# A change to a kernel

A Trainium2 kernel in raw Bass. Each change is traced through the code before it is run; then its result is given, and at the end why.

## The inputs

The reference program's inputs, by name, type and shape:

~~~text
L0_attn_emb: float32 [4, 1024, 128]
L0_attn_Wa_w: float32 [8, 128, 128]
L0_attn_Wa_b: float32 [8, 128]
L0_attn_Wb_w: float32 [8, 128, 128]
L0_attn_Wb_b: float32 [8, 128]
L0_attn_C_w: float32 [8, 128, 128]
L0_attn_C_b: float32 [8, 128]
L0_attn_D_w: float32 [128, 128]
L0_attn_D_b: float32 [128]
L0_attn_Wout_w: float32 [128, 128]
L0_attn_Wout_b: float32 [128]
L0_attn_hn_g: float32 [8, 128]
L0_attn_hn_b: float32 [8, 128]
L0_attn_head_w: float32 [8]
L0_attn_ffn1_w: float32 [512, 128]
L0_attn_ffn1_b: float32 [512]
L0_attn_ffn2_w: float32 [128, 512]
L0_attn_ffn2_b: float32 [128]
L0_attn_proj_w: float32 [128, 128]
L0_attn_proj_b: float32 [128]
L0_attn_norm_g: float32 [128]
L0_attn_norm_b: float32 [128]
L0_ffn_Wfc_s: float32 [128, 512]
L0_ffn_bfc_s: float32 [512]
L0_ffn_Wproj_s: float32 [512, 128]
L0_ffn_bproj_s: float32 [128]
L0_ffn_Wr: float32 [128, 8]
L0_ffn_Wfc: float32 [8, 128, 512]
L0_ffn_bfc: float32 [8, 512]
L0_ffn_Wproj: float32 [8, 512, 128]
L0_ffn_bproj: float32 [8, 128]
L1_attn_Wq: float32 [128, 128]
L1_attn_bq: float32 [128]
L1_attn_Wk: float32 [128, 128]
L1_attn_bk: float32 [128]
L1_attn_Wv: float32 [128, 128]
L1_attn_bv: float32 [128]
L1_attn_Wo: float32 [128, 128]
L1_attn_bo: float32 [128]
L1_ffn_W1: float32 [512, 128]
L1_ffn_b1: float32 [512]
L1_ffn_W2: float32 [128, 512]
L1_ffn_b2: float32 [128]
~~~

## The kernel

This version passes the check below. Parts that the changes do not touch are left out, as marked.

~~~python
from contextlib import ExitStack
import concourse.bass as bass
from concourse import mybir
F32 = mybir.dt.float32
F32R = mybir.dt.float32r
F16 = mybir.dt.float16
U32 = mybir.dt.uint32
I32 = mybir.dt.int32
ACT = mybir.ActivationFunctionType
ALU = mybir.AluOpType
AX_X = mybir.AxisListType.X
P = 128
EPS = 1e-5
class Steps:
    def __init__(self, eng, sem, apart):
        self.apart = apart
        self.eng, self.sem, self.total, self.turn, self.n = eng, sem, 0, 0, 0
    def done(self, ins):
        ins.then_inc(self.sem, 1)
        self.n += 1
    def wait(self):
        self.eng.wait_ge(self.sem, self.total + self.turn + self.n)
    def link(self, ins):
        self.done(ins)
        self.wait()
# ... lines 26 to 29 left out
        self.total, self.n, self.turn, self.per = self.total + self.n, 0, turn * per, per
    def leave(self, turns):
        assert self.n == self.per
        self.total, self.turn, self.n = self.total + turns * self.per, 0, 0
# ... lines 34 to 38 left out
    def at(self, name, n, m=None):
        if m is None:
            return self.sems[name], self.run * self.totals[name] + n
        return self.sems[name][m], self.run * self.totals[name][m] + n
def macaron_kernel(nc, t):
    E = P
    TOKENS, _ = t["x"].shape
    BATCHES = 4
    TB = 4
    TW = TB * P
    TILES = TOKENS // TW
    BLOCKS = TOKENS // P
    MLPS = t["w_mlp"].shape[0]
    EXPERTS = MLPS - 1
    HC = t["w_mlp"].shape[2] // (2 * P)
    NH = t["wa"].shape[1]
# ... lines 55 to 57 left out
    TOP = 2
    assert TW * TILES == TOKENS and SEQ == 2 * TW
    ROWS = TOKENS
    LISTED = TOP * TOKENS // TW + EXPERTS - 1
    with ExitStack() as ctx:
        def sb(name, shape, dt=F32):
            return ctx.enter_context(nc.sbuf_tensor(name, shape, dt))
        def sem(name):
            return ctx.enter_context(nc.semaphore(name))
        bank = [ctx.enter_context(nc.psum_tensor(f"bank{n}", [P, TW], F32)) for n in range(8)]
        xs = nc.dram_tensor("xs", [TOKENS, E], F32, kind="Internal").ap()
# ... lines 69 to 75 stand in the diff
        stage = got[:].rearrange("p a k b e -> p a (k b e)")
        spare_all = sb("spare_all", [P, 8, TW])
# ... lines 78 to 88 left out
        at = [0]
# ... lines 90 to 92 left out
        b_up, b_dn, wroute, ba, bb, cb, db = col(MLPS * HC), col(MLPS), col(EXPERTS), col(NH), col(NH), col(NH), col(1)
# ... lines 94 to 102 left out
        wz = sb("wz", [P, NH, P])
# ... lines 104 to 108 left out
        not_first = sb("not_first", [P, EXPERTS, BLOCKS])
        free_row = sb("free_row", [P, 1])
        token_no = sb("token_no", [P, BLOCKS])
        before = sb("before", [P, P])
# ... lines 113 to 115 left out
        stats = sb("stats", [P, TB, 6])
        mv = sb("mv", [P, TB, 2])
# ... lines 118 to 124 stand in the diff
        hid_lo = sb("hid_lo", [P, 2 * HC, TW], F32R)
        xh = sb("xh", [P, 2, TW], F32R)
        xl = sb("xl", [P, 2, TW], F32R)
        x_hi, x_lo = xh[:, 0], xl[:, 0]
        acc = sb("acc", [P, TW])
        part = sb("part", [P, TW])
        gate_b = sb("gate_b", [P, 2, TW])
        c_dma = sem("weights_loaded")
        x_dma = [sem(f"x_loaded_{n}") for n in range(3)]
        const_ready = sem("const_ready")
        phase_done = sem("phase_done")
        stored = sem("stored")
        dve_steps_sem, pool_steps_sem, act_steps_sem = sem("dve_step"), sem("pool_step"), sem("act_step")
        waits_apart = sem("waits_apart")
        setup_pe, setup_dve = sem("setup_pe"), sem("setup_dve")
        cols_dma, early_dma = sem("cols_loaded"), sem("setup_weights_loaded")
# ... lines 141 to 143 left out
        def turn(pe, out, src):
            for b in range(TB):
                ins = nc.tensor.transpose(out[:, b * P:(b + 1) * P], src(b), ident[:])
            return ins
        def blk(ap, b):
            return ap[:, b * P:(b + 1) * P]
        xn_all = spare_all[:].rearrange("p a (b e) -> p (a b) e", b=TB)
        XIN, YOUT = 4, 4
        xin = spare_all[:, 0:XIN].rearrange("p a (b e) -> p a b e", b=TB)
        y_out = spare_all[:, XIN:XIN + YOUT]
        y_f = [acc[:], part[:]]
        mv_all = sb("mv_all", [P, BLOCKS, 2])
# ... lines 156 to 170 stand in the diff
        marks_lo = sb("marks_lo", [P, 2, TB, P], F16)
        marks_hi = sb("marks_hi", [P, 2, TB, COLUMNS], F16)
# ... lines 173 to 179 left out
        begins = sb("begins", [P, EXPERTS])
        past = sb("past", [P, LISTED, EXPERTS])
        expert_of = sb("expert_of", [P, LISTED])
        is_of = sb("is_of", [P, LISTED, EXPERTS])
        tab_f = sb("tab_f", [P, LISTED])
        tab = sb("tab", [P, LISTED], I32)
# ... lines 186 to 197 stand in the diff
        moe_totals = dict(
# ... lines 199 to 205 stand in the diff
        FETCHED, FETCHED_WIDE = 2, 6
        moe_totals["fetched"] = [16 * TOP * TB * TILES // FETCHED] * FETCHED + [0] * (FETCHED_WIDE - FETCHED)
        moe_sems = {k: [sem(f"moe_{k}_{m}") for m in range(len(n))] if isinstance(n, list) else sem(f"moe_{k}")
# ... lines 209 to 231 stand in the diff
                if i >= 2:
                    pe.wait_ge(*s.at("xT_ready", i - 1))
                turn(pe, bank[5 - i % 2], lambda b: xn_all[:, i * TB + b]).then_inc(s["turned"], 1)
            def find_logits(i):
# ... lines 236 to 242 stand in the diff
                nc.tensor.matmul(bank[6][:, 0:BLOCKS * EXPERTS], every_r[:], picks_r[:], start=True, stop=True, skip_group_check=True)
                nc.tensor.matmul(bank[6][:, BLOCKS * EXPERTS:], before_r[:], picks_r[:], start=True, stop=True, skip_group_check=True)\
                    .then_inc(s["places_in"], 1)
            def add_marks(u):
                pe.wait_ge(*s.at("marked", u + 1))
                for m in range(TB):
# ... lines 249 to 287 stand in the diff
                    pe.wait_ge(*s.at("finished", k))
                if k == 0:
                    pe.wait_ge(*s.at("xT_ready", TILES))
                turn(pe, bank[5], lambda b: blk(y_f[k % 2], b)).then_inc(s["back_in"], 1)
            def step(n):
# ... lines 293 to 315 stand in the diff
                    add_marks(n - FIRST_MARKS - 1)
# ... lines 317 to 326 stand in the diff
                    act.wait_ge(*s.at("back_in", k - 1))
# ... lines 328 to 352 stand in the diff
                k, c = n // HC, n % HC
                if c == 0 and 2 <= k < TILES + 2:
# ... lines 355 to 378 stand in the diff
            g.iota(block_no[:], [[1, LISTED], [0, EXPERTS]], base=0, channel_multiplier=0,
                   allow_small_or_imprecise_dtypes=True).then_inc(const_ready, 1)
            g.iota(token_no[:, BLOCKS // 2:], [[P, BLOCKS // 2]], base=1, channel_multiplier=1,
                   allow_small_or_imprecise_dtypes=True).then_inc(const_ready, 1)
            g.iota(free_row[:], [[0, 1]], base=-TOKENS // 2, channel_multiplier=TOKENS // P,
                   allow_small_or_imprecise_dtypes=True).then_inc(const_ready, 1)
            steps.link(g.memset(not_first[:], 1.0))
            g.memset(not_first[:, :, 0:1], 0.0).then_inc(const_ready, 1)
        def moe_pool(pool, steps, s, first):
# ... lines 388 to 392 left out
                g.tensor_tensor(rstd_all[:, tile], ve_all[:, tile], neg_half[:, 0:TB], ALU.pow).then_inc(s["rstd_ready"], 1)
            def fetch_rows(j):
# ... lines 395 to 401 stand in the diff
                                         in_offset=bass.IndirectOffsetOnAxis(ap=list_row[:, n:n + 1], axis=0))\
                        .then_inc(s["xin_in"][j % XIN], 16)
            for i in range(TILES):
                find_rstd(i)
            if first:
# ... lines 407 to 414 left out
        def moe_fetch(pool, s, i, part_no, ring):
            k, b = part_no // TB, part_no % TB
            if part_no == 0:
                if i == 0:
                    pool.wait_ge(*s.at("spots_ready", 1))
                    for m in range(YOUT):
                        pool.wait_ge(*s.at("y_stored", 16 * len(range(m, LISTED, YOUT)), m))
# ... lines 422 to 427 left out
        def moe_combine(dve, steps, s, i, ring):
            v = nc.vector
            dve.wait_ge(*s.at("fetched", 16 * TOP * TB * (i // ring + 1), i % ring))
# ... lines 431 to 436 left out
        def moe_dve(dve, steps, s, first):
# ... lines 438 to 447 left out
            def normalize(i):
                dve.wait_ge(*s.at("rstd_ready", i + 1))
                for n in range(i * TB, (i + 1) * TB):
                    ins = v.tensor_scalar(xn_all[:, n], X[:, n], mv_all[:, n, 0:1], rstd_all[:, n:n + 1], ALU.subtract, ALU.mult)
                ins.then_inc(s["xn_ready"], 1)
            def route():
                by_token = bank[2][:, 0:BLOCKS * EXPERTS].rearrange("p (n e) -> p n e", e=EXPERTS)
                of_rank = lambda a: a.unsqueeze(2).broadcast_to([P, BLOCKS, EXPERTS])
# ... lines 456 to 469 stand in the diff
            def find_spots():
                W = BLOCKS * EXPERTS
# ... lines 472 to 489 stand in the diff
                steps.link(v.scalar_tensor_tensor(spot_lo[:], spot_hi[:], -float(P), spot_f[:], ALU.mult, ALU.add))
                v.tensor_copy(y_slots[:].rearrange("p k n -> p (k n)"), spot_f[:]).then_inc(s["spots_ready"], 1)
# ... lines 492 to 508 left out
            def find_experts():
# ... lines 510 to 515 left out
                v.tensor_copy(tab[:], tab_f[:]).then_inc(s["table_ready"], 1)
            def find_biases():
# ... lines 518 to 524 left out
                v.tensor_reduce(b_dn_of[:], past[:], AX_X, ALU.add).then_inc(s["table_ready"], 1)
            def find_gains():
                dve.wait_ge(*s.at("tanh_ready", 1))
                v.tensor_scalar(gain_of[:, 0], half_tanh[:], 0.25, 0.25, ALU.mult, ALU.add)
# ... lines 529 to 541 stand in the diff
                if hi_by_dve(n):
                    steps.link(v.tensor_copy(hid_hi[:, q], hid[:, n % HC]))
                v.tensor_tensor(hid_lo[:, q], hid[:, n % HC], hid_hi[:, q].bitcast(F32), ALU.subtract).then_inc(s["lo_done"], 1)
            def evict(k):
                dve.wait_ge(*s.at("down_done", (k + 1) * HC))
                if k >= 2:
                    dve.wait_ge(*s.at("back_in", k - 1))
                if k == TILES:
                    dve.wait_ge(*s.at("table_ready", 2))
                v.tensor_scalar(y_f[k % 2], bank[3 + k % 2][:], b_dn_of[:, k - TILES:k - TILES + 1], None, ALU.add)\
                    .then_inc(s["evicted"], 1)
# ... lines 553 to 561 left out
                    v.tensor_copy(y_out[:, j % YOUT], bank[5][:]).then_inc(s["finished"], 1)
            def step(n):
# ... lines 564 to 572 stand in the diff
                if first and c == 3:
                    setup_dve_at(dve, steps, k - TILES - 2)
                if n == 2 * TILES + 2 * HC:
                    find_gains()
# ... lines 577 to 579 left out
            if first:
                dve.wait_ge(x_dma[1], 16)
            find_stats(1)
# ... lines 583 to 613 stand in the diff
                    find_experts()
                if n == ROWS_AT + 2:
                    find_biases()
            dve.wait_ge(*s.at("finished", NBLK))
            dve.sem_inc(phase_done, 1)
        def store_xn(sp, s, i):
            sp.wait_ge(*s.at("xn_ready", i + 1))
            sp.dma_start(xs[i * TW:(i + 1) * TW].rearrange("(b p) e -> p b e", p=P), xn_all[:, i * TB:(i + 1) * TB])\
                .then_inc(s["xn_stored"], 16)
        def moe_sp(sp, s, first):
            if not first:
                for i in range(TILES):
                    store_xn(sp, s, i)
# ... lines 627 to 633 stand in the diff
                e = sp.value_load(tab[0:1, j:j + 1], min_val=0, max_val=EXPERTS - 1)
                sp.dma_start(wr[:, j % WRING, 0].rearrange("p l n -> p (l n)").bitcast(F32),
                             wq[bass.ds(e, 1), 0].rearrange("a p n -> p (a n)")).then_inc(s["up_in"][j % WRING], 16)
            def load_dn(j):
                if j >= WRING:
                    sp.wait_ge(*s.at("down_done", (TILES + j - WRING + 1) * HC))
                e = sp.value_load(tab[0:1, j:j + 1], min_val=0, max_val=EXPERTS - 1)
                sp.dma_start(wr[:, j % WRING, 1].rearrange("p l n -> p (l n)").bitcast(F32),
                             wq[bass.ds(e, 1), 1].rearrange("a p n -> p (a n)")).then_inc(s["dn_in"][j % WRING], 16)
            def store_y(j):
                sp.wait_ge(*s.at("finished", TILES + j + 1))
# ... lines 645 to 661 left out
        tern = sb("tern", [P, HC * P])
        t_r = sb("t_r", [P, 2, HC * P], F32R)
        def setup_pe_at(pe, piece):
            if piece == 1:
                pe.wait_ge(setup_dve, 1)
                nc.tensor.matmul(bank[6][:, 0:P], head_bias[:].broadcast_to([P, P]), wout, start=True, stop=True).then_inc(setup_pe, 1)
# ... lines 668 to 676 left out
        def setup_dve_at(dve, steps, piece):
# ... lines 678 to 693 left out
            if piece in (2, 3):
                q = piece - 2
                dve.wait_ge(setup_pe, 2 + q)
                half = wz[:, 4 * q:4 * q + 4].rearrange("p h e -> p (h e)")
                v.tensor_tensor(half, half, bank[6][:], ALU.subtract).then_inc(setup_dve, 1)
            if piece == 4:
# ... lines 700 to 705 left out
                v.tensor_reduce(mags2[:, 1:2], scratch, AX_X, ALU.add).then_inc(setup_dve, 1)
# ... lines 707 to 745 left out
        def mix_sems():
            return {k: sem(f"mix_{k}") for k in (
# ... lines 748 to 759 left out
        def mix_pe(pe, s):
            def take_tile(i):
                pe.wait_ge(s["xn_ready"], i + 1)
# ... lines 763 to 769 left out
            def by_token(row, src, w):
# ... lines 771 to 805 left out
            def base(i):
# ... lines 807 to 827 left out
            def down(i, n):
                if n == 0:
                    pe.wait_ge(s["f1_out"], (i + 1) * HC)
                for c in (2 * n, 2 * n + 1):
                    ins = nc.tensor.matmul(bank[7][:], f2[:, c], gelu_sb[:, c], start=(c == 0), stop=(c == HC - 1))
                if n == 1:
                    ins.then_inc(s["f2_in"], 1)
# ... lines 835 to 1005 left out
        def mix_dve(dve, steps, s, moe):
# ... lines 1007 to 1026 left out
            def rest_of_x(i):
                dve.wait_ge(s["x_hi_ready"], i + 1)
                v.tensor_tensor(xl[:, i % 2], bank[7][:], xh[:, i % 2].bitcast(F32), ALU.subtract).then_inc(s["x_lo_ready"], 1)
# ... lines 1030 to 1053 left out
            def scan_head(q):
# ... lines 1055 to 1058 left out
                first = no_carry[:, 0:1] if i % 2 == 0 else carry[:, h:h + 1]
# ... lines 1060 to 1096 left out
                v.tensor_tensor(parts[1], w, parts[0].bitcast(F32), ALU.subtract).then_inc(s["w_lo_ready"], 1)
# ... lines 1098 to 1135 left out
        def tile_at(beat, lag):
            i, rest = divmod(beat - lag, TB)
# ... lines 1138 to 1173 left out
        def l1_pe(pe, s):
            def take(i, n, out):
                pe.wait_ge(s["xn_ready"][n], i + 1)
                turn(pe, out, lambda b: ln_xn[n][:, b]).then_inc(s["xn_turned"][n], 1)
# ... lines 1178 to 1219 left out
            def by_token(out, w, row, src):
# ... lines 1221 to 1304 left out
        def l1_act(act, s):
# ... lines 1306 to 1333 left out
            def keep_projection(i, k):
                act.wait_ge(s["proj_in"], 4 * i + k + 1)
                src = bank[(4, 6)[k % 2]][:]
# ... lines 1337 to 1425 left out
        def l1_dve(dve, steps, s, moe):
# ... lines 1427 to 1436 left out
            def rest_of_hidden(i):
                for c in range(HC):
                    dve.wait_ge(s["up_out"][0], i * HC + c + 1)
                    v.tensor_tensor(hid_parts[1][:, c], ff_hid[0][c], hid_parts[0][:, c].bitcast(F32), ALU.subtract)\
                        .then_inc(s["lo_done"], 1)
            def rest_of_x(i, n):
                dve.wait_ge(s["x_hi"][n], i + 1)
                v.tensor_tensor(ff_lo[n], bank[ff_turn_bank[n]][:], ff_hi[n].bitcast(F32), ALU.subtract).then_inc(s["x_lo"][n], 1)
# ... lines 1445 to 1449 left out
            def read_out(g):
# ... lines 1451 to 1465 left out
                v.tensor_reduce(y_tok[:, b].rearrange("t (h f) -> t h f", h=2), qz[:].rearrange("t h (f n) -> t h f n", n=HD),
                                AX_X, ALU.add).then_inc(s["y_ready"], 1)
# ... lines 1468 to 1512 left out
        def l1_sp(sp, s):
            x_out = t["out"].rearrange("(n p) d -> p n d", p=P)
            for i in range(TILES):
                sp.wait_ge(s["tile_done"][2], i + 1)
                sp.dma_start(x_out[:, i * TB:(i + 1) * TB], X[:, i * TB:(i + 1) * TB]).then_inc(stored, 16)
            sp.wait_ge(stored, 16 * TILES)
# ... lines 1519 to 1521 left out
        block = ctx.enter_context(nc.Block())
        CONSTS_FIRST, CONSTS = 9, 14
# ... lines 1524 to 1542 stand in the diff
            for dst, name in early_loads:
# ... lines 1544 to 1552 stand in the diff
            moe_sp(sp, moe_s[0], True)
            sp.wait_ge(phase_done, 2)
            moe_sp(sp, moe_s[1], False)
            l1_sp(sp, l1_s)
        @block.gpsimd
        def _(pool):
# ... lines 1559 to 1562 left out
            g.affine_select(ident[:], ident[:], [[-1, P]], ALU.not_equal, 1.0, base=0, channel_multiplier=1).then_inc(const_ready, 1)
# ... lines 1564 to 1574 left out
            g.affine_select(before[:], every[:], [[1, P]], ALU.is_ge, 0.0, base=-1, channel_multiplier=-1).then_inc(const_ready, 1)
# ... lines 1576 to 1619 left out
def kernel(**inputs):
# ... lines 1621 to 1624 left out
    HC, W = a["L0_ffn_Wfc_s"].shape[1] // P, P
# ... lines 1626 to 1634 left out
        "w_mlp": np.concatenate([mlps(ffn("Wfc_s"), ffn("Wfc")), chunked(mlps(ffn("Wproj_s"), ffn("Wproj"))).transpose(0, 2, 1, 3)
                                 .reshape(-1, P, HC * W)], 2),
# ... lines 1637 to 1652 left out
~~~

## The check

Each version is built for the chip and then run in the instruction-level simulator with its race detector on. The run must end, and the outputs must be finite and agree with the reference within bounds. A version can fail by a data race, a semaphore race, a deadlock, NaN or inf, wrong values, a read of memory that it has not written, or a refusal by the build. The simulator fills memory that was never written with NaN and refuses most reads of bytes that still belong to an earlier tile.

## Change 1, to the kernel above

~~~diff
--- before.py
+++ after.py
@@ -69,7 +69,7 @@
         ys = nc.dram_tensor("ys", [LISTED * TW, E], F32, kind="Internal").ap()
         wq = nc.dram_tensor("wq", [EXPERTS, 2, P, 2 * HC * P], F32, kind="Internal").ap()
         X = sb("X", [P, BLOCKS, E])
-        ws = sb("ws", [P, 2, 2, HC * P], F32R)
+        w_shared = sb("w_shared", [P, 2, HC * P])
         WRING = 3
         wr = sb("wr", [P, WRING, 2, 2, HC * P], F32R)
         got = sb("got", [P, 2, TOP, TB, E])
@@ -118,7 +118,7 @@
         var_eps = sb("var_eps", [P, TB])
         rstd = sb("rstd", [P, TB])
         xn = sb("xn", [P, TB, E])
-        xT_all = sb("xT", [P, 2, TW])
+        xT_all = sb("xT", [P, TILES, TW])
         xT = xT_all[:, 0]
         hid = sb("hid", [P, HC, TW])
         hid_hi = sb("hid_hi", [P, 2 * HC, TW], F32R)
@@ -156,15 +156,17 @@
         ve_all = sb("ve_all", [P, BLOCKS])
         rstd_all = sb("rstd_all", [P, BLOCKS])
         top, top_at = (sb(k, [P, TOP, BLOCKS]) for k in ("top", "top_at"))
-        equal, ranked, rest = (sb(k, [P, BLOCKS, EXPERTS]) for k in ("equal", "ranked", "rest"))
+        for_while = [a.rearrange("p (n e) -> p n e", e=EXPERTS) for w in (gate_b[:].rearrange("p k n -> p (k n)"), wz[:].rearrange("p h n -> p (h n)"))
+                     for a in (w[:, q * BLOCKS * EXPERTS:(q + 1) * BLOCKS * EXPERTS] for q in range(4))]
+        equal, ranked, rest = for_while[0], for_while[1], for_while[4]
+        at_place = gate_b[:, 1].rearrange("p (k n e) -> p k n e", k=TOP, e=EXPERTS)
         lead = sb("lead", [P, BLOCKS])
         half_tanh = sb("half_tanh", [P, BLOCKS])
         gain_of = sb("gain_of", [P, TOP, BLOCKS])
         pick = sb("pick", [P, TOP, BLOCKS, EXPERTS])
         picks_r = sb("picks_r", [P, BLOCKS * EXPERTS], F32R)
-        newly, upto, base = (sb(k, [P, EXPERTS, BLOCKS]) for k in ("newly", "upto", "base"))
+        newly, upto, base = (a.rearrange("p n e -> p (n e)").rearrange("p (e n) -> p e n", e=EXPERTS) for a in for_while[5:])
         place = sb("place", [P, BLOCKS, EXPERTS])
-        at_place = sb("at_place", [P, TOP, BLOCKS, EXPERTS])
         spot_f, spot_n, spot_hi, spot_lo = (sb(k, [P, TOP * BLOCKS]) for k in ("spot_f", "spot_n", "spot_hi", "spot_lo"))
         COLUMNS = LISTED * TB
         UNITS = TOP * TILES
@@ -186,12 +188,14 @@
         wide = sb("wide", [P, LISTED, HC, EXPERTS])
         b_up_of = sb("b_up_of", [P, LISTED, HC])
         b_dn_of = sb("b_dn_of", [P, LISTED])
+        shared_in = sem("shared_in")
         raw_in = [sem(f"raw_in_{n}") for n in range(2)]
         wq_stored = [sem(f"wq_stored_{n}") for n in range(WRING)]
         w_hi_ready, w_lo_ready = sem("w_hi_ready"), sem("w_lo_ready")
         NBLK = TILES + LISTED
         STEPS = NBLK * HC
-        LAG = HC
+        SHARED = TILES * HC
+        LAG, SHARED_LAG = HC, HC - 1
         RING = 2 * HC
         TAIL = 2 * HC
         assert HC == 4
@@ -199,7 +203,7 @@
             stats_ready=TILES, rstd_ready=TILES, xn_ready=TILES, turned=TILES, xT_ready=TILES, logits_in=TILES, picked=1,
             places_in=1, lead_ready=1, tanh_ready=1, spots_ready=1, marked=UNITS,
             marks_in=UNITS, rows_ready=1, xn_stored=16 * TILES,
-            table_ready=2, taken=NBLK, x_hi_ready=NBLK, x_lo_ready=NBLK, up_done=STEPS, gelu_done=STEPS, lo_done=STEPS,
+            table_ready=2, taken=LISTED, x_hi_ready=LISTED, x_lo_ready=LISTED, up_done=STEPS, gelu_done=STEPS, lo_done=STEPS - SHARED,
             down_done=STEPS, evicted=NBLK, back_in=NBLK, finished=NBLK, combined=TILES)
         moe_totals |= {k: [per * len(range(m, LISTED, ring)) for m in range(ring)] for k, ring, per in (
             ("xin_in", XIN, 16 * TB), ("up_in", WRING, 16), ("dn_in", WRING, 16), ("y_stored", YOUT, 16))}
@@ -209,23 +213,23 @@
                     for k, n in moe_totals.items()}
         FIRST_MARKS = HC
         ROWS_AT = FIRST_MARKS + UNITS + 1
-        def step_beside(i, first):
-            n = i - (4 if first else 1)
-            return n if 0 <= n < HC else None
+        def weights_at(n):
+            return n // 2 if n % 2 == 0 and 2 <= n // 2 < EXPERTS else None
         def up_bank(n):
             return n % 2 if n < HC else n % 3
         def ups_before(n):
             return max([m + 1 for m in range(max(0, n - 3), n) if up_bank(m) == up_bank(n)], default=0)
         def halves(src):
             return src.rearrange("p (h n) -> p h n", h=2)
-        def w_up(k, low, c):
-            half = ws[:, 0, low] if k < TILES else wr[:, (k - TILES) % WRING, 0, low]
-            return half[:, c * P:(c + 1) * P]
-        def w_dn(k, low, c):
-            half = ws[:, 1, low] if k < TILES else wr[:, (k - TILES) % WRING, 1, low]
-            return half[:, c * P:(c + 1) * P]
+        def w_up(j, low, c):
+            return wr[:, j % WRING, 0, low, c * P:(c + 1) * P]
+        def w_dn(j, low, c):
+            return wr[:, j % WRING, 1, low, c * P:(c + 1) * P]
+        def down_at(n):
+            m = n - SHARED_LAG
+            return m if 0 <= m < SHARED else n - LAG if SHARED + LAG <= n < STEPS + LAG else None
         def hi_by_dve(n):
-            return n >= TILES * HC and n % HC == 1
+            return n >= SHARED and n % HC == 1
         def moe_pe(pe, s, first):
             def turn_for_route(i):
                 pe.wait_ge(*s.at("xn_ready", i + 1))
@@ -236,7 +240,7 @@
                 pe.wait_ge(*s.at("xT_ready", i + 1))
                 for b in range(TB):
                     n = i * TB + b
-                    ins = nc.tensor.matmul(bank[2][:, n * EXPERTS:(n + 1) * EXPERTS], blk(xT_all[:, i % 2], b), wroute, start=True, stop=True)
+                    ins = nc.tensor.matmul(bank[2][:, n * EXPERTS:(n + 1) * EXPERTS], blk(xT_all[:, i], b), wroute, start=True, stop=True)
                 ins.then_inc(s["logits_in"], 1)
             def find_places():
                 pe.wait_ge(*s.at("picked", 1))
@@ -249,39 +253,43 @@
                     ins = nc.tensor.matmul(bank[6][:, TW - COLUMNS:], marks_lo[:, u % 2, m], marks_hi[:, u % 2, m],
                                            start=(u == 0 and m == 0), stop=(u == UNITS - 1 and m == TB - 1), skip_group_check=True)
                 ins.then_inc(s["marks_in"], 1)
-            def take(k):
-                if k < TILES:
-                    pe.wait_ge(*s.at("xn_ready", k + 1))
-                else:
-                    pe.wait_ge(*s.at("xin_in", 16 * TB * ((k - TILES) // XIN + 1), (k - TILES) % XIN))
-                if k > 0:
-                    pe.wait_ge(*s.at("x_lo_ready", k))
-                src = (lambda b: xn_all[:, k * TB + b]) if k < TILES else (lambda b: xin[:, (k - TILES) % XIN, b])
-                turn(pe, bank[7], src).then_inc(s["taken"], 1)
+            def take(j):
+                pe.wait_ge(*s.at("xin_in", 16 * TB * (j // XIN + 1), j % XIN))
+                if j > 0:
+                    pe.wait_ge(*s.at("x_lo_ready", j))
+                turn(pe, bank[7], lambda b: xin[:, j % XIN, b]).then_inc(s["taken"], 1)
             def up(n):
                 k, c, out = n // HC, n % HC, bank[up_bank(n)]
-                if c == 0:
-                    pe.wait_ge(*s.at("x_lo_ready", k + 1))
-                    if k == 0 and first:
-                        pe.wait_ge(w_lo_ready, 1)
-                    if k >= TILES:
-                        pe.wait_ge(*s.at("up_in", 16 * ((k - TILES) // WRING + 1), (k - TILES) % WRING))
+                j = k - TILES
+                if n == 0 and first:
+                    pe.wait_ge(shared_in, 16)
+                if j >= 0 and c == 0:
+                    pe.wait_ge(*s.at("x_lo_ready", j + 1))
+                    pe.wait_ge(*s.at("up_in", 16 * (j // WRING + 1), j % WRING))
                 if ups_before(n) > 0:
                     pe.wait_ge(*s.at("gelu_done", ups_before(n)))
-                nc.tensor.matmul(out[:], w_up(k, 0, c), xh[:, k % 2], start=True, stop=False)
-                nc.tensor.matmul(out[:], w_up(k, 1, c), xh[:, k % 2], start=False, stop=False)
-                nc.tensor.matmul(out[:], w_up(k, 0, c), xl[:, k % 2], start=False, stop=True).then_inc(s["up_done"], 1)
+                if j < 0:
+                    nc.tensor.matmul(out[:], w_shared[:, 0, c * P:(c + 1) * P], xT_all[:, k], start=True, stop=True).then_inc(s["up_done"], 1)
+                    return
+                nc.tensor.matmul(out[:], w_up(j, 0, c), xh[:, j % 2], start=True, stop=False)
+                nc.tensor.matmul(out[:], w_up(j, 1, c), xh[:, j % 2], start=False, stop=False)
+                nc.tensor.matmul(out[:], w_up(j, 0, c), xl[:, j % 2], start=False, stop=True).then_inc(s["up_done"], 1)
             def down(n):
                 k, c, q, out = n // HC, n % HC, n % RING, bank[3 + n // HC % 2]
+                j = k - TILES
+                if c == 0 and k >= 2:
+                    pe.wait_ge(*s.at("evicted", k - 1))
+                if j < 0:
+                    pe.wait_ge(*s.at("gelu_done", n + 1))
+                    nc.tensor.matmul(out[:], w_shared[:, 1, c * P:(c + 1) * P], hid[:, n % HC], start=(c == 0), stop=(c == HC - 1))\
+                        .then_inc(s["down_done"], 1)
+                    return
                 if c == 0:
-                    if k >= 2:
-                        pe.wait_ge(*s.at("evicted", k - 1))
-                    if k >= TILES:
-                        pe.wait_ge(*s.at("dn_in", 16 * ((k - TILES) // WRING + 1), (k - TILES) % WRING))
-                pe.wait_ge(*s.at("lo_done", n + 1))
-                nc.tensor.matmul(out[:], w_dn(k, 0, c), hid_hi[:, q], start=(c == 0), stop=False)
-                nc.tensor.matmul(out[:], w_dn(k, 1, c), hid_hi[:, q], start=False, stop=False)
-                nc.tensor.matmul(out[:], w_dn(k, 0, c), hid_lo[:, q], start=False, stop=(c == HC - 1)).then_inc(s["down_done"], 1)
+                    pe.wait_ge(*s.at("dn_in", 16 * (j // WRING + 1), j % WRING))
+                pe.wait_ge(*s.at("lo_done", n - SHARED + 1))
+                nc.tensor.matmul(out[:], w_dn(j, 0, c), hid_hi[:, q], start=(c == 0), stop=False)
+                nc.tensor.matmul(out[:], w_dn(j, 1, c), hid_hi[:, q], start=False, stop=False)
+                nc.tensor.matmul(out[:], w_dn(j, 0, c), hid_lo[:, q], start=False, stop=(c == HC - 1)).then_inc(s["down_done"], 1)
             def back(k):
                 pe.wait_ge(*s.at("evicted", k + 1))
                 if k > 0:
@@ -293,23 +301,23 @@
                 k, c = n // HC, n % HC
                 if n < STEPS:
                     up(n)
-                if LAG <= n < STEPS + LAG:
-                    down(n - LAG)
-                if c == 1 and k + 1 < NBLK:
-                    take(k + 1)
+                if down_at(n) is not None:
+                    down(down_at(n))
+                if c == 1 and TILES <= k + 1 < NBLK:
+                    take(k + 1 - TILES)
                 if c == 2 and 2 <= k < NBLK + 2:
                     back(k - 2)
                 if first and c == 3:
                     setup_pe_at(pe, k - TILES - 2)
             turn_for_route(0)
-            take(0)
             for i in range(TILES):
                 if i + 1 < TILES:
                     turn_for_route(i + 1)
                 find_logits(i)
-                if step_beside(i, first) is not None:
-                    step(step_beside(i, first))
+            for n in range(HC - 1):
+                step(n)
             find_places()
+            step(HC - 1)
             for n in range(HC, STEPS + TAIL):
                 step(n)
                 if 0 <= n - FIRST_MARKS - 1 < UNITS:
@@ -317,10 +325,9 @@
         def moe_act(act, s, first):
             def split_weights(m):
                 act.wait_ge(raw_in[m % 2], 16 * (m // 2 + 1))
-                if m > WRING:
-                    act.wait_ge(wq_stored[(m - 1) % WRING], 16 * ((m - 1) // WRING))
-                dst = ws[:] if m == 0 else wr[:, (m - 1) % WRING]
-                nc.scalar.copy(dst[:, :, 0], halves(stage[:, m % 2])).then_inc(w_hi_ready, 1)
+                if m >= WRING:
+                    act.wait_ge(wq_stored[m % WRING], 32 * (m // WRING))
+                nc.scalar.copy(wr[:, m % WRING, :, 0], halves(stage[:, m % 2])).then_inc(w_hi_ready, 1)
             def evict_shared(k):
                 act.wait_ge(*s.at("down_done", (k + 1) * HC))
                 if k >= 2:
@@ -328,25 +335,25 @@
                 nc.scalar.activation(y_f[k % 2], bank[3 + k % 2][:], ACT.Identity, bias=b_dn[:, 0:1]).then_inc(s["evicted"], 1)
             def copy_for_route(i):
                 act.wait_ge(*s.at("turned", i + 1))
-                if i >= 2:
-                    act.wait_ge(*s.at("logits_in", i - 1))
-                nc.scalar.copy(xT_all[:, i % 2], bank[5 - i % 2][:]).then_inc(s["xT_ready"], 1)
-            def take(k):
-                act.wait_ge(*s.at("taken", k + 1))
-                if k >= 2:
-                    act.wait_ge(*s.at("up_done", (k - 1) * HC))
-                nc.scalar.copy(xh[:, k % 2], bank[7][:]).then_inc(s["x_hi_ready"], 1)
+                nc.scalar.copy(xT_all[:, i], bank[5 - i % 2][:]).then_inc(s["xT_ready"], 1)
+            def take(j):
+                act.wait_ge(*s.at("taken", j + 1))
+                if j >= 2:
+                    act.wait_ge(*s.at("up_done", (TILES + j - 1) * HC))
+                nc.scalar.copy(xh[:, j % 2], bank[7][:]).then_inc(s["x_hi_ready"], 1)
             def gelu(n):
                 k, c = n // HC, n % HC
                 if k == TILES and c == 0:
                     act.wait_ge(*s.at("table_ready", 2))
                 act.wait_ge(*s.at("up_done", n + 1))
-                if n >= HC:
-                    act.wait_ge(*s.at("lo_done", n - HC + 1))
-                if n >= RING:
+                if HC <= n < SHARED + HC:
+                    act.wait_ge(*s.at("down_done", n - HC + 1))
+                if n >= SHARED + HC:
+                    act.wait_ge(*s.at("lo_done", n - SHARED - HC + 1))
+                if n >= SHARED + RING:
                     act.wait_ge(*s.at("down_done", n - RING + 1))
                 bias = b_up[:, c:c + 1] if k < TILES else b_up_of[:, k - TILES, c:c + 1]
-                if not hi_by_dve(n):
+                if n >= SHARED and not hi_by_dve(n):
                     nc.scalar.activation(hid_hi[:, n % RING], bank[up_bank(n)][:], ACT.Gelu_apprx_tanh, bias=bias)
                 nc.scalar.activation(hid[:, n % HC], bank[up_bank(n)][:], ACT.Gelu_apprx_tanh, bias=bias).then_inc(s["gelu_done"], 1)
             def step(n):
@@ -355,24 +362,19 @@
                     evict_shared(k - 2)
                 if n < STEPS:
                     gelu(n)
-                if c == 1 and k + 1 < NBLK:
-                    take(k + 1)
+                if c == 1 and TILES <= k + 1 < NBLK:
+                    take(k + 1 - TILES)
                 if n == 2 * TILES + HC:
                     act.wait_ge(*s.at("lead_ready", 1))
                     nc.scalar.activation(half_tanh[:], lead[:], ACT.Tanh, scale=0.5).then_inc(s["tanh_ready"], 1)
-            copy_for_route(0)
-            take(0)
             for i in range(TILES):
-                if i + 1 < TILES:
-                    copy_for_route(i + 1)
-                if first and i == 2:
-                    split_weights(0)
-                if step_beside(i, first) is not None:
-                    step(step_beside(i, first))
-            for n in range(HC, STEPS + TAIL):
+                copy_for_route(i)
+                if first and i in (4, 6):
+                    split_weights(i // 2 - 2)
+            for n in range(STEPS + TAIL):
                 step(n)
-                if first and n % 3 == 0 and n // 3 - 1 <= EXPERTS:
-                    split_weights(n // 3 - 1)
+                if first and weights_at(n) is not None:
+                    split_weights(weights_at(n))
         def late_consts(g, steps):
             g.iota(block_starts[:], [[0, EXPERTS], [TW, TILES]], base=0, channel_multiplier=0,
                    allow_small_or_imprecise_dtypes=True).then_inc(const_ready, 1)
@@ -395,7 +397,9 @@
                 if j == 0:
                     pool.wait_ge(*s.at("rows_ready", 1))
                     pool.wait_ge(*s.at("xn_stored", 16 * TILES))
-                pool.wait_ge(*s.at("taken", TILES + j - 2))
+                if j >= XIN:
+                    pool.wait_ge(*s.at("taken", j - XIN + 1))
+                pool.wait_ge(*s.at("up_done", HC * (TILES + j - 3) + 2))
                 for b in range(TB):
                     n = j * TB + b
                     g.indirect_dma_start(out=xin[:, j % XIN, b], out_offset=None, in_=xs,
@@ -456,14 +460,14 @@
                 fall = falling[:].unsqueeze(1).broadcast_to([P, BLOCKS, EXPERTS])
                 dve.wait_ge(*s.at("logits_in", TILES))
                 for k in range(TOP):
-                    of = by_token if k == 0 else rest[:]
+                    of = by_token if k == 0 else rest
                     steps.link(v.tensor_reduce(top[:, k], of, AX_X, ALU.max))
-                    steps.link(v.tensor_tensor(equal[:], of, of_rank(top[:, k]), ALU.is_equal))
-                    steps.link(v.tensor_tensor(ranked[:], equal[:], fall, ALU.mult))
-                    steps.link(v.tensor_reduce(top_at[:, k], ranked[:], AX_X, ALU.max))
-                    steps.link(v.tensor_tensor(pick[:, k], ranked[:], of_rank(top_at[:, k]), ALU.is_equal))
+                    steps.link(v.tensor_tensor(equal, of, of_rank(top[:, k]), ALU.is_equal))
+                    steps.link(v.tensor_tensor(ranked, equal, fall, ALU.mult))
+                    steps.link(v.tensor_reduce(top_at[:, k], ranked, AX_X, ALU.max))
+                    steps.link(v.tensor_tensor(pick[:, k], ranked, of_rank(top_at[:, k]), ALU.is_equal))
                     if k == 0:
-                        steps.link(v.scalar_tensor_tensor(rest[:], pick[:, 0], -3.0e38, by_token, ALU.mult, ALU.add))
+                        steps.link(v.scalar_tensor_tensor(rest, pick[:, 0], -3.0e38, by_token, ALU.mult, ALU.add))
                 v.tensor_tensor(picks_r[:].rearrange("p (n e) -> p n e", e=EXPERTS), pick[:, 0], pick[:, 1], ALU.add)\
                     .then_inc(s["picked"], 1)
                 v.tensor_tensor(lead[:], top[:, 0], top[:, 1], ALU.subtract).then_inc(s["lead_ready"], 1)
@@ -472,18 +476,18 @@
                 flat = lambda a: a.rearrange("p e n -> p (e n)")
                 along = lambda a: a.unsqueeze(2).broadcast_to([P, EXPERTS, BLOCKS])
                 dve.wait_ge(*s.at("places_in", 1))
-                steps.link(v.tensor_copy(newly[:], bank[6][:, 0:W].rearrange("p (n e) -> p e n", e=EXPERTS)))
-                steps.link(v.tensor_tensor_scan(flat(upto[:]), flat(not_first[:]), flat(newly[:]), 0.0, ALU.mult, ALU.add))
-                steps.done(v.tensor_tensor(base[:], upto[:], newly[:], ALU.subtract))
+                steps.link(v.tensor_copy(newly, bank[6][:, 0:W].rearrange("p (n e) -> p e n", e=EXPERTS)))
+                steps.link(v.tensor_tensor_scan(flat(upto), flat(not_first[:]), flat(newly), 0.0, ALU.mult, ALU.add))
+                steps.done(v.tensor_tensor(base, upto, newly, ALU.subtract))
                 steps.link(v.tensor_tensor(over[:], upto[:, :, BLOCKS - 1:BLOCKS].broadcast_to([P, EXPERTS, TILES]), block_starts[:], ALU.is_gt))
                 steps.link(v.tensor_reduce(blocks_of[:], over[:], AX_X, ALU.add))
                 steps.link(v.tensor_tensor_scan(ends[:], every[:, 0:EXPERTS], blocks_of[:], 0.0, ALU.mult, ALU.add))
                 steps.link(v.tensor_tensor(begins[:], ends[:], blocks_of[:], ALU.subtract))
-                steps.link(v.scalar_tensor_tensor(upto[:], along(begins[:]), float(TW), base[:], ALU.mult, ALU.add))
+                steps.link(v.scalar_tensor_tensor(upto, along(begins[:]), float(TW), base, ALU.mult, ALU.add))
                 steps.link(v.tensor_tensor(place[:], bank[6][:, W:].rearrange("p (n e) -> p n e", e=EXPERTS),
-                                           upto[:].rearrange("p e n -> p n e"), ALU.add))
-                steps.link(v.tensor_tensor(at_place[:], pick[:], place[:].unsqueeze(1).broadcast_to([P, TOP, BLOCKS, EXPERTS]), ALU.mult))
-                steps.link(v.tensor_reduce(spot_f[:].rearrange("p (k n) -> p k n", k=TOP), at_place[:], AX_X, ALU.add))
+                                           upto.rearrange("p e n -> p n e"), ALU.add))
+                steps.link(v.tensor_tensor(at_place, pick[:], place[:].unsqueeze(1).broadcast_to([P, TOP, BLOCKS, EXPERTS]), ALU.mult))
+                steps.link(v.tensor_reduce(spot_f[:].rearrange("p (k n) -> p k n", k=TOP), at_place, AX_X, ALU.add))
                 steps.link(v.tensor_scalar(spot_n[:], spot_f[:], 0.5 - P / 2, 1.0 / P, ALU.add, ALU.mult))
                 steps.link(v.tensor_scalar(spot_n[:], spot_n[:], 12582912.0, None, ALU.add))
                 steps.link(v.tensor_scalar(spot_hi[:], spot_n[:], -12582912.0, None, ALU.add))
@@ -529,13 +533,13 @@
                 steps.link(v.tensor_scalar(gain_of[:, 1], half_tanh[:], -0.25, 0.25, ALU.mult, ALU.add))
             def split_weights(m):
                 dve.wait_ge(w_hi_ready, m + 1)
-                dst = ws[:] if m == 0 else wr[:, (m - 1) % WRING]
+                dst = wr[:, m % WRING]
                 v.tensor_tensor(dst[:, :, 1], halves(stage[:, m % 2]), dst[:, :, 0].bitcast(F32), ALU.subtract).then_inc(w_lo_ready, 1)
-            def rest_of_x(k):
-                dve.wait_ge(*s.at("x_hi_ready", k + 1))
-                if k >= 2:
-                    dve.wait_ge(*s.at("up_done", (k - 1) * HC))
-                v.tensor_tensor(xl[:, k % 2], bank[7][:], xh[:, k % 2].bitcast(F32), ALU.subtract).then_inc(s["x_lo_ready"], 1)
+            def rest_of_x(j):
+                dve.wait_ge(*s.at("x_hi_ready", j + 1))
+                if j >= 2:
+                    dve.wait_ge(*s.at("up_done", (TILES + j - 1) * HC))
+                v.tensor_tensor(xl[:, j % 2], bank[7][:], xh[:, j % 2].bitcast(F32), ALU.subtract).then_inc(s["x_lo_ready"], 1)
             def split_hidden(n):
                 dve.wait_ge(*s.at("gelu_done", n + 1))
                 q = n % RING
@@ -564,9 +568,9 @@
                 k, c = n // HC, n % HC
                 if c == 0 and TILES + 2 <= k < NBLK + 2:
                     evict(k - 2)
-                if c == 2 and k + 1 < NBLK:
-                    rest_of_x(k + 1)
-                if n < STEPS:
+                if c == 2 and TILES <= k + 1 < NBLK:
+                    rest_of_x(k + 1 - TILES)
+                if SHARED <= n < STEPS:
                     split_hidden(n)
                 if c == 3 and 2 <= k < NBLK + 2:
                     finish(k - 2)
@@ -583,31 +587,26 @@
             find_stats(2)
             for i in range(TILES):
                 normalize(i)
-                if i == 2:
-                    rest_of_x(0)
                 if i + 3 < TILES:
                     if first and i + 3 == TB:
                         dve.wait_ge(x_dma[2], 16)
                     find_stats(i + 3)
-                if first and i == 4:
-                    split_weights(0)
             if first:
                 v.tensor_copy(before_r[:], before[:])
                 v.tensor_copy(every_r[:], every[:])
                 v.tensor_copy(column_no16[:], column_no[:])
+                split_weights(0)
+                split_weights(1)
             route()
-            for n in range(HC - 1):
-                step(n)
             if first:
                 dve.wait_ge(const_ready, CONSTS)
             find_spots()
-            step(HC - 1)
             for n in range(HC, STEPS + TAIL):
                 if n == ROWS_AT:
                     keep_rows()
                 step(n)
-                if first and n % 3 == 0 and n // 3 - 1 <= EXPERTS:
-                    split_weights(n // 3 - 1)
+                if first and weights_at(n) is not None:
+                    split_weights(weights_at(n))
                 if 0 <= n - FIRST_MARKS < UNITS:
                     mark(n - FIRST_MARKS)
                 if n == ROWS_AT - 3:
@@ -627,7 +626,7 @@
             sp.wait_ge(*s.at("table_ready", 1))
             if first:
                 for m in range(WRING):
-                    sp.wait_ge(wq_stored[m], 16 * len(range(m, EXPERTS, WRING)))
+                    sp.wait_ge(wq_stored[m], 32 * len(range(m, EXPERTS, WRING)))
             def load_up(j):
                 if j >= WRING:
                     sp.wait_ge(*s.at("up_done", (TILES + j - WRING + 1) * HC))
@@ -1524,19 +1523,20 @@
         @block.sync
         def _(sp):
             x_in = t["x"].rearrange("(n p) d -> p n d", p=P)
-            def load_raw(m):
-                if m >= 2:
-                    sp.wait_ge(w_lo_ready, m - 1)
-                sp.dma_start(stage[:, m % 2], t["w_mlp"][m]).then_inc(raw_in[m % 2], 16)
+            def load_raw(e):
+                if e >= 2:
+                    sp.wait_ge(w_lo_ready, e - 1)
+                sp.dma_start(stage[:, e % 2], t["w_mlp"][e + 1]).then_inc(raw_in[e % 2], 16)
             def store_parts(e):
-                sp.wait_ge(w_lo_ready, e + 2)
+                sp.wait_ge(w_lo_ready, e + 1)
                 for h in range(2):
-                    ins = sp.dma_start(wq[e, h], wr[:, e % WRING, h].rearrange("p l n -> p (l n)").bitcast(F32))
-                    ins.then_inc(wq_stored[e % WRING], 16)
+                    sp.dma_start(wq[e, h], wr[:, e % WRING, h].rearrange("p l n -> p (l n)").bitcast(F32))\
+                        .then_inc(wq_stored[e % WRING], 16)
             sp.dma_start(X[:, 0:TB], x_in[:, 0:TB]).then_inc(x_dma[0], 16)
             sp.dma_start(cols[:], t["cols"]).then_inc(cols_dma, 16)
             sp.dma_start(X[:, TB:4 * TB], x_in[:, TB:4 * TB]).then_inc(x_dma[1], 16)
             sp.dma_start(X[:, 4 * TB:BLOCKS], x_in[:, 4 * TB:]).then_inc(x_dma[2], 16)
+            sp.dma_start(w_shared[:].rearrange("p h n -> p (h n)"), t["w_mlp"][0]).then_inc(shared_in, 16)
             load_raw(0)
             load_raw(1)
             sp.dma_start(rows[:], t["rows"].partition_broadcast(P)).then_inc(early_dma, 16)
@@ -1544,9 +1544,10 @@
                 sp.dma_start(dst[:], t[name]).then_inc(early_dma, 16)
             for i in range(TILES):
                 store_xn(sp, moe_s[0], i)
-            for m in range(2, MLPS):
-                load_raw(m)
-                store_parts(m - 2)
+            for e in range(2, EXPERTS):
+                load_raw(e)
+                store_parts(e - 2)
+            store_parts(EXPERTS - 2)
             store_parts(EXPERTS - 1)
             for dst, name in late_loads:
                 sp.dma_start(dst[:], t[name]).then_inc(c_dma, 16)
~~~

### Trace

1. Inventory, in diff order.
- `ws` [P,2,2,512] F32R gives way to `w_shared` [P,2,512] F32. `xT` grows from 2 to TILES slots.
- `equal, ranked, at_place` become views of `gate_b`. `rest, newly, upto, base` become views of `wz`.
- New: `shared_in`, `SHARED`, `SHARED_LAG`, `weights_at`, `down_at`. Totals of `taken`, `x_hi_ready`, `x_lo_ready`, `lo_done` shrink.
- PE: shared up/down are single fp32 matmuls from `xT_all` and `hid`. `take` serves listed blocks only. `find_places` sits between steps 2 and 3.
- ACT: expert-only weight split, new gelu waits, plain route copies.
- Pool: `fetch_rows` waits on `taken` and `up_done`.
- DVE: view operands; splits 0 and 1 before `route`; no steps 0 to 3.
- SP: shared load, `load_raw(e)` for experts, `wq_stored` counted by 32.

2. Sizes. `BATCHES = 4` and `SEQ == 2 * TW` suggest 4096 tokens: TILES 8, BLOCKS 32. Bank 6 split at BLOCKS*EXPERTS with both parts equal gives 256, so EXPERTS 8, LISTED 23, NBLK 31, STEPS 124, SHARED 32. SBUF per partition: `xT` +12 KiB, weights -4 KiB, routing buffers -(6+2) KiB. Net growth is zero. `gate_b` has 1024 words, four views of 256; `wz` with NH 8 has four more. `at_place` takes 512 words of `gate_b[:, 1]`, disjoint from `equal` and `ranked`.

3. Do the views clobber live data? `rest` is written in `route` and `upto` in `find_spots`, before step 4. The visible update of `wz` is `v.tensor_tensor(half, half, bank[6][:], ALU.subtract)` in setup pieces 2 and 3, at n = 4*12+3 = 51 and 55. It reads an earlier content of `wz`, and its first writer is left out. An early load of `wz` would collide with `rest`; a late load comes after `store_parts(7)`, which needs `w_lo_ready` 8, after `find_spots`. The printed lines do not decide this; it remains the largest unknown. In the second MoE, PE's mix reads of `wz` precede `logits_in`, which DVE awaits before `rest`.

4. View legality. Each view is contiguous after its rearrange; `flat(upto)` merges to 256 words. The DVE chain keeps its `link` calls, so `newly` completes before the scan. `base` is only `done`, but the following `link` waits for the accumulated count before `upto` is rewritten.

5. Shared up. `up(0)` waits `shared_in` 16; a single DMA fills both halves of `w_shared`. `up(n)` reads `xT_all[:, k]` without its own wait, but `find_logits(0..7)` on PE already waited `xT_ready` through 8. Both operands are F32 and each output is one 512-word bank, so the operands are legal. `up_done` still increments once in the early return.

6. Banks. Steps 0 to 3 use banks 0,1,0,1; step 4 uses 1, step 5 uses 2. DVE reads logits from bank 2 during `route`; `find_places` waits `picked`, before step 5. `up(4)` waits `gelu_done` 4, which also covers `up(6)` in bank 0 although `ups_before(6)` is 0. Bank 4 takes `down(4)` at step 7, after all route copies.

7. Down schedule. `down_at(3)` = 0, `down_at(34)` = 31, `down_at(35)`: 32 is outside SHARED and 35 < 36, so None. `down_at(36)` = 32 and `down_at(127)` = 123. Nothing is skipped or repeated. Could lag 3 deadlock with `hid`? `gelu(4)` needs `down_done` 1 from PE step 3, which needs `gelu_done` 1. `gelu(35)` needs `down_done` 32 from step 34. `gelu(36)` needs `lo_done` 1, which is `split_hidden(32)`. `gelu(40)` needs `down_done` 33 from step 36. All producers precede.

8. `hid_hi` and `hid_lo`: `down(32)` waits `lo_done` 1, `down(123)` waits 92, the new total. For c == 1 DVE writes `hid_hi` first with a link. ACT skips that write under the same condition.

9. Eviction. ACT `evict_shared(0)` at n=8 waits `down_done` 4 from PE step 6; `down(8)` at step 11 waits `evicted` 1. Can DVE's `evict(8)` at n=40 increment ahead of ACT's `evict(7)`? `finish(7)` runs at n=39; its wait is left out, and these lines keep their order. `back(7)` itself waits `evicted` 8, and `down(32)` waits `evicted` 7.

10. `take(j)`. At k=7, c=1, n=29, PE takes j=0 into bank 7; ACT copies it, DVE subtracts at n=30, and `up(32)` waits `x_lo_ready` 1. `take(1)` waits `x_lo_ready` 1. Reuse of `xh[:, 0]` at j=2 waits `up_done` 36, past the ups of block 8. The last take is k=29, j=22.

11. `fetch_rows(0)` waits `rows_ready`, `xn_stored` 128 and `up_done` 22. Slots 0 to 3 overlay xn tiles 0 to 3, whose route transposes precede any up and whose stores are awaited. `fetch_rows(4)` waits `taken` 1. `fetch_rows(22)` waits `up_done` 110, below `up` 117 that precedes `take(22)`. `keep_rows` stands at DVE n=21 and PE adds mark 15 at step 20, both before `take(0)` at 29. No cycle appears.

12. Weight split. ACT handles m=0 and 1 at i=4 and 6; DVE's halves come before `route`. `weights_at` gives m=2..7 at n=4,6,..,14, within both loops. `load_raw(2)` waits `w_lo_ready` 1. Split 3 waits `wq_stored[0]` 32, both DMAs of e=0. Split 7 waits `wq_stored[1]` 64, for e=1 and e=4; `store_parts(4)` follows `load_raw(6)`, which waits `w_lo_ready` 5. `store_parts(4)` is issued only after split 4 waited 32, so counts of one semaphore do not mix. The Trainium skill's DMA page says only a full count proves landing and warns about sharing between transfers in flight; the two halves here are always awaited together. Final waits are 96, 96, 64, for 3, 3 and 2 experts. `store_parts` runs for 0..5 in the loop, then 6 and 7.

13. Startup circularity: DVE needs `w_hi_ready` 2 before `route`; ACT reaches it after route copy 6; PE turns need only `xn_ready` and `xT_ready`, and DVE normalizes all tiles first. `load_raw(0)` and `load_raw(1)` have no waits. The chain closes. The unlinked copies to `before_r` and `every_r` precede `picked` in DVE's FIFO, which PE awaits.

14. Removed DVE steps 0 to 3 contain no eligible action: `split_hidden` starts at 32, `finish` at k=2, `rest_of_x` at k=7.

15. Weighing. Every printed count, bank handover and ring closes. The riskiest new access is `rest` and its neighbours over `wz`. The visible use at n=51 is later, but the line that first fills `wz` is left out, so part of the risk stays open. Next comes `gate_b`, whose other uses are unseen. With no fault following from the printed lines, the forecast is that the version passes.

Verdict before the run: it passes the check (chance of passing: 70 in 100).

### Result

The version passed the check.

## Why change 1 passed

A near version was refused by the build:

~~~text
AssertionError: ran out of SBUF while allocating tensor tern (dt.float32[128, 512]); need 2048B, have 1944B (base=227400, top=229344)
  line 1649, in kernel: macaron_kernel(nc, t)
  line 659, in macaron_kernel: tern = sb("tern", [P, HC * P])
  line 64, in sb: return ctx.enter_context(nc.sbuf_tensor(name, shape, dt))
~~~

From that version to this one (the hunks that bear on the fault; 4 others are left out):

~~~diff
--- before.py
+++ after.py
@@ -157,5 +157,8 @@
         rstd_all = sb("rstd_all", [P, BLOCKS])
         top, top_at = (sb(k, [P, TOP, BLOCKS]) for k in ("top", "top_at"))
-        equal, ranked, rest = (sb(k, [P, BLOCKS, EXPERTS]) for k in ("equal", "ranked", "rest"))
+        for_while = [a.rearrange("p (n e) -> p n e", e=EXPERTS) for w in (gate_b[:].rearrange("p k n -> p (k n)"), wz[:].rearrange("p h n -> p (h n)"))
+                     for a in (w[:, q * BLOCKS * EXPERTS:(q + 1) * BLOCKS * EXPERTS] for q in range(4))]
+        equal, ranked, rest = for_while[0], for_while[1], for_while[4]
+        at_place = gate_b[:, 1].rearrange("p (k n e) -> p k n e", k=TOP, e=EXPERTS)
         lead = sb("lead", [P, BLOCKS])
         half_tanh = sb("half_tanh", [P, BLOCKS])
@@ -163,7 +166,6 @@
         pick = sb("pick", [P, TOP, BLOCKS, EXPERTS])
         picks_r = sb("picks_r", [P, BLOCKS * EXPERTS], F32R)
-        newly, upto, base = (sb(k, [P, EXPERTS, BLOCKS]) for k in ("newly", "upto", "base"))
+        newly, upto, base = (a.rearrange("p n e -> p (n e)").rearrange("p (e n) -> p e n", e=EXPERTS) for a in for_while[5:])
         place = sb("place", [P, BLOCKS, EXPERTS])
-        at_place = sb("at_place", [P, TOP, BLOCKS, EXPERTS])
         spot_f, spot_n, spot_hi, spot_lo = (sb(k, [P, TOP * BLOCKS]) for k in ("spot_f", "spot_n", "spot_hi", "spot_lo"))
         COLUMNS = LISTED * TB
@@ -325,5 +327,5 @@
                 act.wait_ge(raw_in[m % 2], 16 * (m // 2 + 1))
                 if m >= WRING:
-                    act.wait_ge(wq_stored[m % WRING], 16 * (m // WRING))
+                    act.wait_ge(wq_stored[m % WRING], 32 * (m // WRING))
                 nc.scalar.copy(wr[:, m % WRING, :, 0], halves(stage[:, m % 2])).then_inc(w_hi_ready, 1)
             def evict_shared(k):
~~~

The easiest place to break was SBUF space. TILES is 8, so `xT_all` grows by 12288 B a partition, and `w_shared` gives back only 4096 B of `ws`. The version holds because `equal`, `ranked` and `at_place` become views of `gate_b`, and `rest`, `newly`, `upto` and `base` become views of `wz`. That is six buffers of 1024 B and one of 2048 B, 8192 B in all, so these edits sum to zero.

The near version kept those seven as `sb` tensors. Its message says `tern` needed 2048 B and had 1944 B, 104 B short; `t_r` would have needed 4096 B more. The deciding rule, that every `sb` must fit below `top=229344`, comes from the message. The skill's SBUF page gives about 208 KiB usable, which is less than that top.

Sharing is safe only while the hosts are idle. The printed `wz` update comes with pieces 2 and 3, at steps 51 and 55, after `find_spots`. The first fill of `wz` is left out.

The near version also waited `16 * (m // WRING)`. In the kernel and in this version each expert adds 32; the near version's own `store_parts` is not printed, and is taken to do the same. By the skill's DMA page, such a count does not prove that both stores have landed. The build stopped first, so that count was not run. The passing kernel waited 16 as well. This version waits for 32.

The trace in hindsight. The forecast was right. Step 2 decided it: +12 KiB, -4 KiB, -(6+2) KiB, net zero, which the near version's refusal confirms as the margin that mattered. Step 12 recounts correctly: waits of 32 and 64 in the ring, and 96, 96, 64 at the end.

Step 2 inferred 8 tiles and 8 experts from shapes. Step 3 rested on left-out lines for who first fills `wz`, step 15 likewise for the other uses of `gate_b`, and step 9 for the wait in `finish`. The pass settles those doubts for the simulator's run, not for the chip.

To carry over. When a change enlarges one SBUF buffer and pays by turning scratch tensors into views of others, add up the bytes of both sides, then check that each host holds nothing live while its views are used. Where two DMAs per item increment one semaphore, check that the wait counts both.
